# A change to a kernel

A Trainium2 kernel in raw Bass. Each change is traced through the code before it is run; then its result is given, and at the end why.

## The inputs

From the reference program:

~~~python
kernel_name = 'mk_xattn_ffn_d1_seqx_r4_72a2ea'
~~~

The reference program's inputs, by name, type and shape:

~~~text
x: float32 [32, 128, 256]
ctx_1024: float32 [32, 128, 256]
L0_xattn_igate_kernel: float32 [768, 4]
L0_xattn_igate_bias: float32 [4]
L0_xattn_fgate_kernel: float32 [768, 4]
L0_xattn_fgate_bias: float32 [4]
L0_xattn_outnorm_scale: float32 [256]
L0_ffn_router_w: float32 [8, 256]
L0_ffn_w1: float32 [8, 256, 1024]
L0_ffn_w2: float32 [8, 1024, 256]
~~~

## The kernel

This version passes the check below. Parts that the changes do not touch are left out, as marked.

~~~python
from contextlib import ExitStack
import numpy as np
import concourse.bass as bass
from concourse import mybir
ALU = mybir.AluOpType
ACT = mybir.ActivationFunctionType
AX = mybir.AxisListType
F32, F16, BF16, I32 = mybir.dt.float32, mybir.dt.float16, mybir.dt.bfloat16, mybir.dt.int32
P = 128
NB, S, D = 32, 128, 256
NH, DH = 4, 64
NE, HID = 8, 1024
G = 4
NG = NB // G
NT = NB * S
CK = D // P
MK = HID // P
R = G * NH
FG = 32
PARTS = 3
KP = 32 * (PARTS - 1) + 32
ROW = D + 4
REGION = NT + P
RING = 3
TILES = -(-(2 * NT // P + NE - 1) // RING) * RING
SPARE = NE * REGION
WSCALE = 16.0
W1, W2 = CK * HID, MK * D
EPS = 1e-5
NEG = -1e30
C_IDENT = 0
C_W8 = C_IDENT + P
C_EBASE = C_W8 + NE
C_THR = C_EBASE + NE
C_TILE = C_THR + NB
C_TOK = C_TILE + TILES
C_F32 = C_TOK + G
B_IDENT = 0
B_MASK = B_IDENT + P
B_SEL = B_MASK + 2 * P
B_HSEL = B_SEL + G * P
B_HMASK = B_HSEL + G * NH * P
B_TRI = B_HMASK + NH
B_ONES = B_TRI + P
C_BF = B_ONES + P
def after(eng, sem, value):
    if isinstance(value, int) and value <= 0:
        return
    eng.wait_ge(sem, value)
def apart(eng, sem):
    eng.sem_inc(sem, 1)
def build(nc, x, ctx_in, ig_k, ig_b, fg_k, fg_b, gamma, router_w, w1, w2, cf, cb, pad_rows, out):
    with ExitStack() as stack:
        def sb(name, shape, dt=F32):
            return stack.enter_context(nc.sbuf_tensor(name, shape, dt))
        def ps(name, shape, dt=F32):
            return stack.enter_context(nc.psum_tensor(name, shape, dt))
        def sem(name):
            return stack.enter_context(nc.semaphore(name))
        rows = nc.dram_tensor("rows", (SPARE + P, ROW), F32, kind="Internal").ap()
        wsplit = nc.dram_tensor("wsplit", (NE, P, 2 * (W1 + W2)), F16, kind="Internal").ap()
# ... lines 62 to 125 left out
        km1 = sb("km1", [P, G])
        km2 = sb("km2", [P, G])
        oh1 = sb("oh1", [P, G, NE])
        oh2 = sb("oh2", [P, G, NE])
        msk = sb("msk", [P, G, NE], F16)
        cum = sb("cum", [P, NE], F16)
        csum = sb("csum", [P, NE])
        sf = sb("sf", [P, 2, G])
        d21 = sb("d21", [P, G])
        e21 = sb("e21", [P, G])
        den = sb("den", [P, G])
        c1 = sb("c1", [P, G])
        c2 = sb("c2", [P, G])
        rb = sb("rb", [P, G, NE])
        a1 = sb("a1", [P, G, NE])
        a2 = sb("a2", [P, G, NE])
        slot = [sb(f"slot{p}", [P, 2, G], I32) for p in range(2)]
        tok = sb("tok", [P, G])
        wcv = [sb(f"wcv{p}", [P, 2 * (W1 + W2)], F16) for p in range(2)]
        wring = sb("wring", [P, RING, 2 * (W1 + W2)], F16)
        wst = [wring[:, p, :].bitcast(F32) for p in range(2)]
        te3 = xn2[:, :, :].rearrange("p r d -> p (r d)")[:, 0:NE * NB].rearrange("p (e j) -> p e j", e=NE)
        te = sb("te", [P, NE])
        ncnt = sb("ncnt", [P, NE])
        ctl = sb("ctl", [P, NE])
        wt = sb("wt", [P, NE])
        le, lw = (t[:, :, :].rearrange("p a n -> p (a n)")[:, 0:TILES * NE].rearrange("p (i e) -> p i e", e=NE)
                  for t in (dt_[0], ct[0]))
        idr = sb("idr", [P, TILES])
        etab = sb("etab", [P, TILES])
        adr = sb("adr", [P, TILES])
        ad2 = sb("ad2", [P, TILES])
        chg = sb("chg", [P, TILES])
        tab = sb("tab", [P, 3, TILES], I32)
        padr = sb("padr", [P, NE], I32)
        xrow = [sb(f"xrow{i}", [P, ROW]) for i in range(RING)]
        free = dt_[0][:, :, :].rearrange("p a n -> p (a n)")
        xT = [free[:, D * i:D * (i + 1)].bitcast(F16).rearrange("p (j n) -> p j n", j=2 * CK) for i in range(RING)]
        gf = [dt_[1][:, a, :] for a in range(2)]
        gh, gl = ([ct[0][:, i, :].bitcast(F16)[:, 4 * P * a:4 * P * (a + 1)].rearrange("p (m n) -> p m n", m=4)
                   for a in range(2)] for i in range(2))
        cw0 = sb("cwd", [P, 1])
        cw = [sb(f"cw{i}", [P, 1]) for i in range(RING)]
        yc = free[:, D * RING:D * (RING + 1)]
        yo = [ct[1][:, :, :].rearrange("p a n -> p (a n)")[:, D * i:D * (i + 1)] for i in range(RING)]
        dst = [sb(f"dst{i}", [P, 1], I32) for i in range(RING)]
        bank = [ps(f"bank{i}", [P, 512]) for i in range(8)]
        T0, T1, KE, KO, DE, DO, UB, SF = bank
        TB, KB, DB = [T0, T1], [KE, KO], [DE, DO]
        VB = [UB, KE, KO, UB]
        LG, RK = DE[:, 0:G * NE], DO[:, 0:G * NE]
        s_cst = sem("constants_loaded")
        s_cbf = sem("selectors_cast")
        s_prep = sem("prepared_by_vector")
        s_prepg = sem("prepared_by_pool")
        s_rwt = sem("router_transposed")
        s_rwc = sem("router_copied")
        s_x = [sem(f"x_loaded{p}") for p in range(2)]
        s_c = [sem(f"ctx_loaded{p}") for p in range(2)]
        s_xc = [sem(f"x_copied{p}") for p in range(2)]
        s_vc = sem("values_centred")
        s_wst = [sem(f"weights_loaded{p}") for p in range(2)]
        s_bn1 = sem("x_stats")
        s_mv1 = sem("x_mean_var")
        s_ve1 = sem("x_var_eps")
        s_rs1 = sem("x_rstd")
        s_xn = sem("x_normed")
        s_tq = sem("qk_transposed")
        s_qk = sem("qk_copied")
        s_gt = sem("gates_summed")
        s_vs = sem("ctx_summed")
        s_vm = sem("ctx_means")
        s_ga = sem("gate_abs")
        s_ge = sem("gate_exp")
        s_gl = sem("gate_log")
        s_gmn = sem("gate_min")
        s_gcs = sem("gate_cumsum")
        s_gi = sem("gate_input")
        s_ng = sem("gate_ng")
        s_gmx = sem("gate_cummax")
        s_gnm = sem("gate_neg_logd")
        s_pt = sem("gate_parts")
        s_gr = sem("gate_rests")
        s_mb = sem("gate_blocks")
        s_nT = sem("neg_logd_transposed")
        s_en = sem("neg_logd_exp")
        s_d = sem("logd_summed")
        s_dt = sem("decay_ready")
        s_kq = sem("kq_ready")
        s_ct = sem("scores_ready")
        s_pv = sem("pv_ready")
        s_u = sem("pv_copied")
        s_sq = sem("pv_squared")
        s_ss = sem("pv_sumsq")
        s_n = sem("normaliser_steps")
        s_hrs = sem("head_rstd")
        s_tt = sem("head_scaled")
        s_tg = sem("head_gamma")
        s_x1 = sem("x1_ready")
        s_x1o = [sem(f"x1_stored{p}") for p in range(2)]
        s_bn2 = sem("x1_stats")
# ... lines 227 to 237 left out
        s_km = sem("top_two_steps")
        s_sl = sem("slot_steps")
        s_sf = sem("slot_sums")
        s_cu = sem("count_steps")
        s_mt = sem("meta_steps")
        s_msk = sem("expert_masks")
        s_e21 = sem("router_exp")
        s_rank = sem("ranks_ready")
        s_slot = sem("slots_ready")
# ... lines 247 to 275 left out
        N_CST = 16 * (7 + 2 * G)
        N_PREP = 6
        def groups(eng, step):
            def group(g):
                return (g, g % 2, g // 2) if 0 <= g < NG else None
            for t in range(-2, 2):
                step(*(group(t + i) for i in (2, 1, 0, -1, -2)))
            with eng.Fori(1, NG // 2 - 1) as q:
                even = [(2 * q + 2 * i, 0, q + i) for i in (1, 0, -1)]
                odd = [(2 * q + 2 * i + 1, 1, q + i) for i in (1, 0, -1)]
                step(even[0], odd[1], even[1], odd[2], even[2])
                step(odd[0], even[0], odd[1], even[1], odd[2])
            for t in range(NG - 2, NG + 2):
                step(*(group(t + i) for i in (2, 1, 0, -1, -2)))
        def tiles(eng, tile):
            for i in range(RING):
                tile(i, i, 0)
            with eng.Fori(1, TILES // RING - 1) as it:
                for i in range(RING):
                    tile(RING * it + i, i, it)
            for i in range(RING):
                tile(TILES - RING + i, i, TILES // RING - 1)
        block = stack.enter_context(nc.Block())
        @block.sync
        def _(sp):
# ... lines 301 to 313 left out
            def load_x(g, p, q):
                after(sp, s_xn, G * (g - 1))
                apart(sp, s_apart["sp"])
                after(sp, s_xc[p], 16 * q)
                if isinstance(g, int) and g == 0:
                    return
                sp.dma_start(xt[p][:, :, :], x[bass.ds(g * G, G)].rearrange("b p d -> p b d")).then_inc(s_x[p], 16)
            def load_c(g, p, q):
                after(sp, s_tq, G * (g - 1))
                after(sp, s_vc, g - 1)
                sp.dma_start(ctn[p][:, :, :], ctx_in[bass.ds(g * G, G)].rearrange("b p d -> p b d")
                             ).then_inc(s_c[p], 16)
            def load_w(g, p, q):
                after(sp, s_wl1, g - 1)
                after(sp, s_wl2, g - 1)
                sp.dma_start(wst[p][:, 0:W1].rearrange("p (c n) -> p c n", c=CK),
                             w1[bass.ds(g, 1)].rearrange("o (c p) n -> p (o c) n", p=P)).then_inc(s_wst[p], 16)
                sp.dma_start(wst[p][:, W1:W1 + W2].rearrange("p (m n) -> p m n", m=MK),
                             w2[bass.ds(g, 1)].rearrange("o (m p) n -> p (o m) n", p=P)).then_inc(s_wst[p], 16)
            def copy_x(g, p, q):
                sp.wait_ge(s_x[p], 16 * (q + 1))
                apart(sp, s_apart["sp"])
                after(sp, s_xn2, G * (g - 1))
                apart(sp, s_apart["sp"])
                after(sp, s_x1o[p], 16 * q)
                sp.dma_start(x1[p][:, :, :], xt[p][:, :, :]).then_inc(s_xc[p], 16)
            def store_x1(g, p, q):
                sp.wait_ge(s_x1, g + 1)
                sp.dma_start(out[bass.ds(g * G * P, G * P), :].rearrange("(b p) d -> p b d", p=P),
                             x1[p][:, :, :]).then_inc(s_x1o[p], 16)
            def store_w(g, p, q):
                sp.wait_ge(s_wl1, g + 1)
                sp.wait_ge(s_wl2, g + 1)
                sp.dma_start(wsplit[bass.ds(g, 1)].rearrange("o p n -> (o p) n"), wcv[p][:, :]).then_inc(s_wo[p], 16)
            def step(k, n, t, m, l):
                if t:
                    copy_x(*t)
                if k:
                    load_c(*k)
                if n:
                    load_w(*n)
                if k:
                    load_x(*k)
                if m:
                    store_w(*m)
                    store_x1(*m)
# ... lines 360 to 364 left out
            for p in range(2):
                sp.wait_ge(s_sc[p], 16 * 2 * G * NG // 2)
                sp.wait_ge(s_wo[p], 16 * NG // 2)
            for e in range(NE):
                r = sp.value_load(padr[0:1, e:e + 1], min_val=e * REGION, max_val=e * REGION + NT)
# ... lines 370 to 372 left out
            def tile(i, k, it):
                after(sp, s_xtp, i - RING + 1)
                after(sp, s_cw, i - RING + 1)
                r = sp.value_load(tab[0:1, 1, bass.ds(i, 1)], min_val=0, max_val=SPARE)
                sp.dma_start(xrow[k][:, :], rows[bass.ds(r, P), :]).then_inc(s_xr[k], 16)
                after(sp, s_m2, 2 * (i - RING + 1))
                e = sp.value_load(tab[0:1, 0, bass.ds(i, 1)], min_val=0, max_val=NE - 1)
                need = sp.value_load(tab[0:1, 2, bass.ds(i, 1)], min_val=0, max_val=1)
                sp.dma_start(wring[:, k, :], wsplit[bass.ds(e, 1)].rearrange("o p n -> (o p) n"),
                             cond=need).then_inc(s_wr[k], 16)
            tiles(sp, tile)
            sp.wait_ge(s_sa, 16 * TILES)
        @block.tensor
        def _(pe):
            pe.wait_ge(s_cst, N_CST)
            for c in range(CK):
                mm = pe.transpose(SF[:, c * NE:(c + 1) * NE], rw[:, c * P:(c + 1) * P], ident[0:NE, 0:NE])
            mm.then_inc(s_rwt, 1)
            pe.wait_ge(s_rwc, 1)
            pe.wait_ge(s_prep, N_PREP + 1)
            pe.wait_ge(s_prepg, 3)
            def turn(g, p, q, b):
                pe.wait_ge(s_xn, G * g + b + 1)
                after(pe, s_qk, G * g + b - 1)
                if b < 2:
                    after(pe, s_rTc, 2 * (g - 3) + b + 1)
                if b == 0:
                    pe.wait_ge(s_c[p], 16 * (q + 1))
                for j in range(CK):
                    pe.transpose(TB[b % 2][:, j * P:(j + 1) * P], xn[:, b, j * P:(j + 1) * P], ident)
                for j in range(CK):
                    mm = pe.transpose(TB[b % 2][:, (CK + j) * P:(CK + j + 1) * P],
                                      ctn[p][:, b, j * P:(j + 1) * P], ident)
                mm.then_inc(s_tq, 1)
            def gates(g, p, q, b):
                pe.wait_ge(s_qk, G * g + b + 1)
                if b == 0:
                    after(pe, s_en, g)
                for j in range(2 * CK):
                    mm = pe.matmul(SF[0:FG + R, 0:P], gate_wb[:, j, b, :], qkT[p][:, b, j, :],
                                   start=(b == 0 and j == 0), stop=(b == G - 1 and j == 2 * CK - 1))
                mm.then_inc(s_gt, 1)
            def neg_logd_turn(g, p, q):
                pe.wait_ge(s_gnm, g + 1)
                after(pe, s_en, g)
                apart(pe, s_apart["pe"])
                pe.transpose(SF[:, 3 * P:3 * P + R], gnm[:, :], ident[0:R, 0:R]).then_inc(s_nT, 1)
            def logd(g, p, q, h):
                after(pe, s_dt, 2 * (2 * g + h))
                if h == 0:
                    after(pe, s_lgc, g - 1)
                    after(pe, s_sl, 3 * g - 5)
                    pe.wait_ge(s_mb, g + 1)
                    pe.wait_ge(s_pt, PARTS * (g + 1))
                for par in range(2):
                    for b2 in range(2):
                        b = 2 * h + b2
                        o = DB[par][:, b2 * 2 * P:(b2 + 1) * 2 * P]
                        hs = B_HSEL + (b * 2 + par) * 2 * P
                        pe.matmul(o, cbf[0:KP, B_SEL + b * P:B_SEL + (b + 1) * P],
                                  mblk[p][:, 2 * par:2 * par + 2, :], start=True, stop=False)
                        pe.matmul(o, parts[p][:, 0, :], cbf[0:KP, hs:hs + 2 * P], start=False, stop=False)
                        mm = pe.matmul(o, cbf[:, B_IDENT:B_IDENT + P], cbf[:, B_MASK:B_MASK + 2 * P],
                                       start=False, stop=True)
                    mm.then_inc(s_d, 1)
            def scores(g, p, q, h):
                after(pe, s_ct, 2 * (2 * g + h))
                if h == 0:
                    after(pe, s_u, G * g - 1)
                    after(pe, s_sq, G * g - 1)
                for b2 in range(2):
                    b = 2 * h + b2
                    for hp in range(2):
                        for par in range(2):
                            rows_ = slice(DH * par, DH * par + DH)
                            o = KB[par][:, (2 * b2 + hp) * P:(2 * b2 + hp + 1) * P]
                            mm = pe.matmul(o, qkT[p][rows_, b, CK + hp, :], qkT[p][rows_, b, hp, :],
                                           start=True, stop=True)
                mm.then_inc(s_kq, 1)
            def values(g, p, q, b):
                pe.wait_ge(s_ct, 2 * (2 * g + (b + 1) // 2 + 1) if b < 3 else 4 * (g + 1))
                if b == 0:
                    pe.wait_ge(s_vc, g + 1)
                if b in (0, 3):
                    after(pe, s_u, G * g + (1 if b else 0))
                    after(pe, s_sq, G * g + (1 if b else 0))
                for h4 in range(NH):
                    c0 = (2 * (b % 2) + h4 // 2) * P
                    mm = pe.matmul(VB[b][:, h4 * (DH + 1):(h4 + 1) * (DH + 1)],
                                   ct[b // 2][:, h4 % 2, c0:c0 + P], vt[p][:, b, h4, :],
                                   start=True, stop=True)
                mm.then_inc(s_pv, 1)
            def router_turn(g, p, q, h):
                pe.wait_ge(s_xn2, G * g + 2 * h + 2)
                after(pe, s_qk, G * (min(g + 3, NG) if isinstance(g, int) else g + 3))
                for b2 in range(2):
                    for j in range(CK):
                        mm = pe.transpose(TB[h][:, (2 * b2 + j) * P:(2 * b2 + j + 1) * P],
                                          xn2[:, 2 * h + b2, j * P:(j + 1) * P], ident)
                mm.then_inc(s_rt, 1)
            def logits(g, p, q):
                after(pe, s_dt, 4 * (min(g + 2, NG) if isinstance(g, int) else g + 2) - 1)
                for b in range(G):
                    pe.wait_ge(s_rTc, 2 * g + b // 2 + 1)
                    for j in range(CK):
                        mm = pe.matmul(LG[:, b * NE:(b + 1) * NE], rT[:, b, j, :], rwT[:, j, :],
                                       start=(j == 0), stop=(j == CK - 1))
                mm.then_inc(s_lg, 1)
            def ranks(g, p, q):
                pe.wait_ge(s_msk, g + 1)
                after(pe, s_dt, 4 * (min(g + 2, NG) if isinstance(g, int) else g + 2))
                after(pe, s_cu, 2 * g)
                pe.matmul(RK, tri_h[:, :], msk[:, :, :], start=True, stop=False, skip_group_check=True)
                for n in range(1, G):
                    pe.matmul(RK[:, n * NE:], ones_h[:, :], msk[:, 0:G - n, :], start=False,
                              stop=False, skip_group_check=True)
                for b in range(G):
                    mm = pe.matmul(RK[:, b * NE:(b + 1) * NE], ones_h[:, :], cum[:, :], start=False,
                                   stop=(b == G - 1), skip_group_check=True)
                mm.then_inc(s_rank, 1)
            def step(k, n, t, m, l):
                if n:
                    turn(*n, 0)
                    turn(*n, 1)
                if l:
                    ranks(*l)
                if n:
                    gates(*n, 0)
                    turn(*n, 2)
                    gates(*n, 1)
                    turn(*n, 3)
                    gates(*n, 2)
                    gates(*n, 3)
                if t:
                    for h in range(2):
                        logd(*t, h)
                        scores(*t, h)
                if m:
                    router_turn(*m, 0)
                    router_turn(*m, 1)
                if t:
                    values(*t, 0)
                    values(*t, 1)
                if m:
                    logits(*m)
                if t:
                    values(*t, 2)
                    values(*t, 3)
                if n:
                    neg_logd_turn(*n)
            groups(pe, step)
            pe.wait_ge(s_meta, NG)
            pe.matmul(T0[:, 0:NE], ones_h[:, :], cum[:, :], start=True, stop=True).then_inc(s_cnt, 1)
            XP, YP, HPS = SF, [KE, KO, UB], [DE, DO]
            xp = XP[:, 0:CK * P].bitcast(F16)
            def turn(i, k, it):
                pe.wait_ge(s_xr[k], 16 * (it + 1))
                after(pe, s_xtc, i)
                xr = xrow[k][:, :].bitcast(F16)
                for j in range(2 * CK):
                    mm = pe.transpose(xp[:, j * P:(j + 1) * P], xr[:, j * P:(j + 1) * P], ident_h[:, :])
                mm.then_inc(s_xtp, 1)
            def hidden(i, k, it, a):
                if a == 0:
                    pe.wait_ge(s_wr[k], 16 * (it + 1))
                    pe.wait_ge(s_xtc, i + 1)
                after(pe, s_gf, 2 * i + a - 1)
                after(pe, s_gh, 2 * i + a - 1)
                for m4 in range(4):
                    m = 4 * a + m4
                    o = HPS[a][:, m4 * P:(m4 + 1) * P]
                    for c in range(CK):
                        hi = wring[:, k, c * HID + m * P:c * HID + (m + 1) * P]
                        lo = wring[:, k, W1 + c * HID + m * P:W1 + c * HID + (m + 1) * P]
                        pe.matmul(o, hi, xT[k][:, c, :], start=(c == 0), stop=False)
                        pe.matmul(o, hi, xT[k][:, CK + c, :], start=False, stop=False)
                        mm = pe.matmul(o, lo, xT[k][:, c, :], start=False, stop=(c == CK - 1))
                mm.then_inc(s_h, 1)
            def output(i, k, a):
                pe.wait_ge(s_gh, 2 * i + a + 1)
                pe.wait_ge(s_glo, 2 * i + a + 1)
                if a == 0:
                    after(pe, s_yo, i - RING + 1)
                for m4 in range(4):
                    w = 2 * W1 + (4 * a + m4) * 2 * D
                    pe.matmul(YP[k][:, 0:2 * D], gh[a][:, m4, :], wring[:, k, w:w + 2 * D],
                              start=(a == 0 and m4 == 0), stop=False, skip_group_check=True)
                    mm = pe.matmul(YP[k][:, D:2 * D], gl[a][:, m4, :], wring[:, k, w:w + D],
                                   start=False, stop=(a == 1 and m4 == 3), skip_group_check=True)
                mm.then_inc(s_m2, 1)
            def tile(i, k, it):
                hidden(i, k, it, 0)
                if not (isinstance(i, int) and i == 0):
                    output(i - 1, (k - 1) % RING, 1)
                hidden(i, k, it, 1)
                if not (isinstance(i, int) and i == TILES - 1):
                    turn(i + 1, (k + 1) % RING, it + (k + 1) // RING)
                output(i, k, 0)
            pe.wait_ge(s_slot, 2 * NG)
            turn(0, 0, 0)
            tiles(pe, tile)
            output(TILES - 1, RING - 1, 1)
        @block.scalar
        def _(act):
            def turned(g, p, q, b):
                act.wait_ge(s_tq, G * g + b + 1)
                if b == 0:
                    after(act, s_kq, 2 * (g - 1))
                act.activation(qkT[p][:, b, :, :], TB[b % 2][:, :].rearrange("p (j n) -> p j n", j=2 * CK),
                               ACT.Copy).then_inc(s_qk, 1)
            def log_sigmoid(g, p, q):
                act.wait_ge(s_gt, G * (g + 1))
                after(act, s_gcs, g)
                act.activation(ga[:, :], SF[FG:FG + R, 0:P], ACT.Abs, bias=gate_b[FG:FG + R, :]).then_inc(s_ga, 1)
                act.wait_ge(s_ga, g + 1)
                act.activation(ge[:, :], ga[:, :], ACT.Exp, scale=-1.0).then_inc(s_ge, 1)
                act.wait_ge(s_ge, g + 1)
                act.activation(gl_[:, :], ge[:, :], ACT.Ln, bias=1.0).then_inc(s_gl, 1)
            def exp_neg_logd(g, p, q):
                act.wait_ge(s_nT, g + 1)
                after(act, s_n, 5 * (g - 1))
                act.activation(en[p][:, :], SF[:, 3 * P:3 * P + R], ACT.Exp).then_inc(s_en, 1)
            def decay(g, p, q, h):
                for par in range(2):
                    act.wait_ge(s_d, 2 * (2 * g + h) + par + 1)
                    after(act, s_ct, 2 * (2 * g + h - 2) + par + 1)
                    act.activation(dt_[h][:, par, :], DB[par][:, :], ACT.Exp).then_inc(s_dt, 1)
            def values(g, p, q, b):
                act.wait_ge(s_pv, G * g + b + 1)
                if b == 0:
                    after(act, s_tt, g)
                    after(act, s_n, 5 * g)
                    after(act, s_ss, g)
                hd = VB[b][:, 0:NH * (DH + 1)].rearrange("p (h d) -> p h d", h=NH)
                act.activation(u[:, NH * b:NH * (b + 1), :], hd, ACT.Copy).then_inc(s_u, 1)
                act.activation(sq[:, NH * b:NH * (b + 1), :], hd[:, :, 0:DH], ACT.Square).then_inc(s_sq, 1)
            def split_w1(g, p, q):
                act.wait_ge(s_wst[p], 32 * (q + 1))
                after(act, s_wo[p], 16 * q)
                act.activation(wcv[p][:, 0:W1], wst[p][:, 0:W1], ACT.Copy, scale=WSCALE).then_inc(s_wh1, 1)
            def scale_w2(g, p, q):
                act.activation(wst[p][:, W1:W1 + W2], wst[p][:, W1:W1 + W2], ACT.Copy, scale=WSCALE).then_inc(s_w16, 1)
            def split_w2(g, p, q):
                act.wait_ge(s_w16, g + 1)
                act.activation(wcv[p][:, 2 * W1:].rearrange("p (m k n) -> p m k n", m=MK, k=2)[:, :, 0, :],
                               wst[p][:, W1:W1 + W2].rearrange("p (m n) -> p m n", m=MK), ACT.Copy
                               ).then_inc(s_wh2, 1)
            def row_high(g, p, q):
                act.wait_ge(s_xn2, G * (g + 1))
                act.wait_ge(s_free, g + 1)
                act.activation(rowb[p][:, :, 0:D // 2].bitcast(F16), xn2[:, :, :], ACT.Copy).then_inc(s_hi, 1)
            def router_turned(g, p, q, h):
                act.wait_ge(s_rt, 2 * g + h + 1)
                if h == 0:
                    after(act, s_lg, g)
                act.activation(rT[:, 2 * h:2 * h + 2, :, :],
                               TB[h][:, :].rearrange("p (b j n) -> p b j n", b=2, j=CK),
                               ACT.Copy).then_inc(s_rTc, 1)
            def router_exp(g, p, q):
                act.wait_ge(s_rk, 10 * g + 8)
                after(act, s_meta, g)
                act.activation(e21[:, :], d21[:, :], ACT.Exp).then_inc(s_e21, 1)
            def step(k, n, t, m, l):
                if t:
                    split_w1(*t)
                if n:
                    for b in range(G):
                        turned(*n, b)
                if t:
                    decay(*t, 0)
                    scale_w2(*t)
                    decay(*t, 1)
                if n:
                    log_sigmoid(*n)
                if t:
                    split_w2(*t)
                if m:
                    row_high(*m)
                    router_turned(*m, 0)
                    router_turned(*m, 1)
                if t:
                    for b in range(G):
                        values(*t, b)
                if n:
                    exp_neg_logd(*n)
                if m:
                    router_exp(*m)
            act.wait_ge(s_cst, N_CST)
            groups(act, step)
            HPS, YP = [DE, DO], [KE, KO, UB]
            def gelu(i, a):
                act.wait_ge(s_h, 2 * i + a + 1)
                after(act, s_glo, 2 * i + a - 1)
                act.activation(gf[a], HPS[a][:, :], ACT.Gelu, scale=1.0 / WSCALE).then_inc(s_gf, 1)
                after(act, s_m2, 2 * i + a - 1)
                act.activation(gh[a][:, :, :], HPS[a][:, :].rearrange("p (m n) -> p m n", m=4), ACT.Gelu,
                               scale=1.0 / WSCALE).then_inc(s_gh, 1)
            def cross(i, k):
                act.wait_ge(s_m2, 2 * i + 2)
                act.wait_ge(s_cw, i + 1)
                after(act, s_yo, i)
                act.activation(yc, YP[k][:, D:2 * D], ACT.Copy, scale=cw[k][:, :]).then_inc(s_yc, 1)
            def tile(i, k, it):
                gelu(i, 0)
                if not (isinstance(i, int) and i == 0):
                    cross(i - 1, (k - 1) % RING)
                gelu(i, 1)
            act.wait_ge(s_ct, 4 * NG)
            tiles(act, tile)
            cross(TILES - 1, RING - 1)
        @block.vector
        def _(dve):
            for p in range(2):
                dve.memset(parts[p][:, :, :], 0.0).then_inc(s_prep, 1)
            dve.memset(cum[:, :], 0.0).then_inc(s_prep, 1)
            dve.memset(gate_wb[:, :, :, :], 0.0).then_inc(s_prep, 1)
            dve.wait_ge(s_cst, N_CST)
            dve.tensor_tensor(gate_w[:, CK:2 * CK, :, :], gate_w[:, CK:2 * CK, :, :],
                              gate_w[:, 2 * CK:3 * CK, :, :], ALU.add).then_inc(s_prep, 1)
            dve.wait_ge(s_prep, N_PREP - 1)
            for b in range(G):
                for i in range(2):
                    cp = dve.tensor_copy(gate_wb[:, :, b, FG * i + NH * b:FG * i + NH * (b + 1)],
                                         gate_w[:, 0:2 * CK, i, :])
            cp.then_inc(s_prep, 1)
            dve.tensor_copy(cbf[:, :], wring[:, RING - 1, :].bitcast(F32)[:, 0:C_BF]).then_inc(s_cbf, 1)
            dve.wait_ge(s_rwt, 1)
            dve.tensor_copy(rwT[:, :, :], SF[:, 0:CK * NE].rearrange("p (c e) -> p c e", c=CK)).then_inc(s_rwc, 1)
            dve.wait_ge(s_prep, N_PREP)
            w8 = cst[:, C_W8:C_W8 + NE].unsqueeze(1).to_broadcast([P, G, NE])
            def spread(t):
                return t[:, :].unsqueeze(2).to_broadcast([P, G, NE])
            def x_stats(g, p, q):
                dve.wait_ge(s_x[p], 16 * (q + 1))
                for b in range(G):
                    after(dve, s_mv1, G * (g - 1) + b + 1)
                    dve.bn_stats(st1[:, b, :], xt[p][:, b, :]).then_inc(s_bn1, 1)
                after(dve, s_xn, G * g)
                after(dve, s_ve1, g)
                for b in range(G):
                    dve.wait_ge(s_bn1, G * g + b + 1)
                    apart(dve, s_apart["dve"])
                    dve.bn_aggr(mv1[:, b, :], st1[:, b, :]).then_inc(s_mv1, 1)
            def x_norm(g, p, q):
                dve.wait_ge(s_rs1, g + 1)
                after(dve, s_tq, G * g)
                for b in range(G):
                    dve.tensor_scalar(xn[:, b, :], xt[p][:, b, :], mv1[:, b, 0:1], rs1[:, b:b + 1],
                                      ALU.subtract, ALU.mult).then_inc(s_xn, 1)
            def ctx_means(g, p, q):
                dve.wait_ge(s_c[p], 16 * (q + 1))
                after(dve, s_vm, g)
                dve.reduce_sum(vsum[:, :], ctn[p][:, :, :].rearrange("p b (h d) -> p (b h) d", h=NH), AX.X
                               ).then_inc(s_vs, 1)
                dve.wait_ge(s_vs, g + 1)
                after(dve, s_vc, g)
                dve.tensor_scalar(vmean[:, :], vsum[:, :], 1.0 / DH, None, ALU.mult).then_inc(s_vm, 1)
            def scores(g, p, q, h):
                dve.wait_ge(s_kq, 2 * g + h + 1)
                after(dve, s_pv, G * (g - 1) + 2 * h + 2)
                for par in range(2):
                    dve.wait_ge(s_dt, 2 * (2 * g + h) + par + 1)
                    dve.scalar_tensor_tensor(ct[h][:, par, :], KB[par][:, :], DH ** -0.5, dt_[h][:, par, :],
                                             ALU.mult, ALU.mult).then_inc(s_ct, 1)
            def x1_stats(g, p, q):
                dve.wait_ge(s_x1, g + 1)
                for b in range(G):
                    after(dve, s_mv2, G * (g - 1) + b + 1)
                    dve.bn_stats(st2[:, b, :], x1[p][:, b, :]).then_inc(s_bn2, 1)
                after(dve, s_xn2, G * g)
                after(dve, s_ve2, g)
                for b in range(G):
                    dve.wait_ge(s_bn2, G * g + b + 1)
                    apart(dve, s_apart["dve"])
                    dve.bn_aggr(mv2[:, b, :], st2[:, b, :]).then_inc(s_mv2, 1)
            def x1_norm(g, p, q):
                dve.wait_ge(s_rs2, g + 1)
                for b in range(G):
                    dve.tensor_scalar(xn2[:, b, :], x1[p][:, b, :], mv2[:, b, 0:1], rs2[:, b:b + 1],
                                      ALU.subtract, ALU.mult).then_inc(s_xn2, 1)
            def split_w1(g, p, q):
                dve.wait_ge(s_wh1, g + 1)
                dve.scalar_tensor_tensor(wcv[p][:, W1:2 * W1], wst[p][:, 0:W1], WSCALE, wcv[p][:, 0:W1],
                                         ALU.mult, ALU.subtract).then_inc(s_wl1, 1)
            def top_two(t, m):
                if m:
                    g = m[0]
                    dve.wait_ge(s_lg, g + 1)
                    after(dve, s_rk, 10 * g)
                    dve.tensor_copy(lg[:, :, :], LG.rearrange("p (b e) -> p b e", b=G)).then_inc(s_lgc, 1)
                if m:
                    dve.wait_ge(s_lgc, g + 1)
# ... lines 765 to 818 left out
            def gates_biased(g, p, q):
                dve.wait_ge(s_ga, g + 1)
                dve.tensor_scalar(gmn[:, :], SF[FG:FG + R, 0:P], gate_b[FG:FG + R, :], 0.0, ALU.add, ALU.min
                                  ).then_inc(s_gmn, 1)
                dve.tensor_scalar(gi[:, :], SF[0:R, 0:P], gate_b[0:R, :], -1.0, ALU.add, ALU.mult
                                  ).then_inc(s_gi, 1)
            def slots(g, p, q):
                dve.wait_ge(s_rank, g + 1)
                dve.wait_ge(s_rk, 10 * g + 10)
                dve.tensor_tensor(rb[:, :, :], RK.rearrange("p (b e) -> p b e", b=G),
                                  cst[:, C_EBASE:C_EBASE + NE].unsqueeze(1).to_broadcast([P, G, NE]),
                                  ALU.add).then_inc(s_sl, 1)
                dve.tensor_tensor(cum[:, :], cum[:, :], csum[:, :], ALU.add).then_inc(s_cu, 2)
                dve.wait_ge(s_e21, g + 1)
                dve.tensor_scalar(den[:, :], e21[:, :], 1.0, None, ALU.add).then_inc(s_mt, 1)
                dve.wait_ge(s_sl, 3 * g + 1)
                dve.tensor_tensor(a1[:, :, :], oh1[:, :, :], rb[:, :, :], ALU.mult).then_inc(s_sl, 1)
                dve.tensor_tensor(a2[:, :, :], oh2[:, :, :], rb[:, :, :], ALU.mult).then_inc(s_sl, 1)
                dve.wait_ge(s_mt, 5 * g + 1)
                dve.reciprocal(c1[:, :], den[:, :]).then_inc(s_mt, 1)
                dve.wait_ge(s_free, g + 1)
                dve.wait_ge(s_sl, 3 * g + 3)
                for k, a in enumerate((a1, a2)):
                    dve.reduce_sum(sf[:, k, :], a[:, :, :], AX.X).then_inc(s_sf, 1)
                dve.wait_ge(s_mt, 5 * g + 2)
                dve.tensor_tensor(c2[:, :], e21[:, :], c1[:, :], ALU.mult).then_inc(s_mt, 1)
                dve.wait_ge(s_sf, 2 * g + 2)
                dve.tensor_copy(slot[p][:, :, :], sf[:, :, :]).then_inc(s_slot, 2)
                dve.wait_ge(s_mt, 5 * g + 3)
                dve.tensor_tensor(den[:, :], c1[:, :], c2[:, :], ALU.subtract).then_inc(s_mt, 1)
                dve.tensor_scalar(rowb[p][:, :, D + 2], c2[:, :], 1.0 / WSCALE, None, ALU.mult)
                dve.tensor_scalar(rowb[p][:, :, D + 3], km1[:, :], -1.0, float(NE), ALU.mult, ALU.add)
                dve.tensor_copy(rowb[p][:, :, D].bitcast(I32), tok[:, :]).then_inc(s_mt, 1)
                dve.wait_ge(s_mt, 5 * g + 5)
                dve.tensor_scalar(tok[:, :], tok[:, :], float(G * P), None, ALU.add)
                dve.tensor_scalar(rowb[p][:, :, D + 1], den[:, :], 1.0 / WSCALE, None, ALU.mult
                                  ).then_inc(s_meta, 1)
            def scans(g, p, q):
                dve.wait_ge(s_gl, g + 1)
                dve.wait_ge(s_gmn, g + 1)
                dve.tensor_tensor_scan(gcs[:, :], gmn[:, :], gl_[:, :], 0.0, ALU.add, ALU.subtract).then_inc(s_gcs, 1)
                dve.wait_ge(s_gcs, g + 1)
                dve.wait_ge(s_gi, g + 1)
                dve.tensor_tensor(gm[:, 0, :], gi[:, :], gcs[:, :], ALU.add).then_inc(s_ng, 1)
                dve.wait_ge(s_ng, g + 1)
                dve.tensor_tensor_scan(gm[:, 1, :], gm[:, 0, :], gm[:, 0, :], 3e38, ALU.min, ALU.min).then_inc(s_gmx, 1)
                dve.wait_ge(s_gmx, g + 1)
                after(dve, s_nT, g)
                dve.tensor_tensor(gnm[:, :], gm[:, 1, :], gcs[:, :], ALU.subtract).then_inc(s_gnm, 1)
            def gate_parts(g, p, q):
                after(dve, s_d, 4 * (g - 1))
                dve.tensor_copy(parts[p][0:R, :, :], gm[:, :, :]).then_inc(s_pt, 1)
                dve.wait_ge(s_pt, PARTS * g + 1)
                dve.tensor_tensor(gr[:, :, :], gm[:, :, :], parts[p][0:R, :, :], ALU.subtract).then_inc(s_gr, 1)
                dve.wait_ge(s_gr, 3 * g + 1)
                dve.tensor_copy(parts[p][32:32 + R, :, :], gr[:, :, :]).then_inc(s_pt, 1)
                dve.tensor_copy(grb[:, :, :], gr[:, :, :]).then_inc(s_gr, 1)
                dve.wait_ge(s_gr, 3 * g + 2)
                dve.tensor_tensor(gr2[:, :, :], gr[:, :, :], grb[:, :, :], ALU.subtract).then_inc(s_gr, 1)
                dve.wait_ge(s_gr, 3 * g + 3)
                dve.tensor_copy(parts[p][64:64 + R, :, :], gr2[:, :, :]).then_inc(s_pt, 1)
                dve.wait_ge(s_pt, PARTS * (g + 1))
                dve.tensor_tensor(mblk[p][:, :, :], parts[p][:, 1:2, :].to_broadcast([KP, NH, P]),
                                  cbf[0:KP, B_HMASK:B_HMASK + NH].unsqueeze(2).to_broadcast([KP, NH, P]),
                                  ALU.mult).then_inc(s_mb, 1)
            def head_norm(g, p, q):
                dve.wait_ge(s_hrs, g + 1)
                after(dve, s_rt, 2 * g)
                after(dve, s_hi, g)
                after(dve, s_lo, g)
                dve.tensor_tensor(hn, u[:, :, 0:DH], hrs[:, :].unsqueeze(2).to_broadcast([P, R, DH]),
                                  ALU.mult).then_inc(s_tt, 1)
                dve.wait_ge(s_tt, g + 1)
                dve.tensor_tensor(xn2[:, :, :], xn2[:, :, :], gam[:, :].unsqueeze(1).to_broadcast([P, G, D]),
                                  ALU.mult).then_inc(s_tg, 1)
            def step(k, n, t, m, l):
                if l:
                    slots(*l)
                if k:
                    x_stats(*k)
                if m:
                    head_norm(*m)
                if n:
                    ctx_means(*n)
                if t:
                    split_w1(*t)
                if m:
                    x1_stats(*m)
                if t:
                    scores(*t, 0)
                if m:
                    x1_norm(*m)
                if t:
                    scores(*t, 1)
                if n:
                    gates_biased(*n)
                    scans(*n)
                if k:
                    x_norm(*k)
                if n:
                    gate_parts(*n)
                top_two(t, m)
            dve.tensor_copy(ident_h[:, :], ident)
            dve.wait_ge(s_cbf, 1)
            dve.tensor_copy(tri_h[:, :], cbf[:, B_TRI:B_TRI + P])
            dve.tensor_copy(tok[:, :], cst[:, C_TOK:C_TOK + G])
            dve.tensor_copy(ones_h[:, :], cbf[:, B_ONES:B_ONES + P]).then_inc(s_prep, 1)
            groups(dve, step)
            step = [0]
            def link(ins):
                step[0] += 1
                ins.then_inc(s_tb, 1)
                dve.wait_ge(s_tb, step[0])
            i_b = cst[:, C_TILE:C_TILE + TILES]
            dve.wait_ge(s_cnt, 1)
            dve.wait_ge(s_lo, NG)
            link(dve.tensor_copy(ncnt[:, :], T0[:, 0:NE]))
            link(dve.tensor_tensor(te3[:, :, :], ncnt[:, :].unsqueeze(2).to_broadcast([P, NE, NB]),
                                   cst[:, C_THR:C_THR + NB].unsqueeze(1).to_broadcast([P, NE, NB]), ALU.is_gt))
            link(dve.reduce_sum(te[:, :], te3[:, :, :], AX.X))
            link(dve.tensor_tensor_scan(ctl[:, :], te[:, :], te[:, :], 0.0, ALU.add, ALU.bypass))
            link(dve.tensor_scalar(wt[:, :], te[:, :], -1.0, float(REGION // P), ALU.mult, ALU.add))
            link(dve.tensor_tensor(le[:, :, :], i_b.unsqueeze(2).to_broadcast([P, TILES, NE]),
                                   ctl[:, :].unsqueeze(1).to_broadcast([P, TILES, NE]), ALU.is_ge))
            link(dve.reduce_sum(idr[:, :], le[:, :, :], AX.X))
            link(dve.tensor_scalar(etab[:, :], idr[:, :], float(NE - 1), None, ALU.min))
            link(dve.tensor_tensor(lw[:, :, :], le[:, :, :], wt[:, :].unsqueeze(1).to_broadcast([P, TILES, NE]),
                                   ALU.mult))
            link(dve.reduce_sum(adr[:, :], lw[:, :, :], AX.X))
            link(dve.tensor_tensor(ad2[:, :], adr[:, :], i_b, ALU.add))
            link(dve.tensor_scalar(adr[:, :], ad2[:, :], float(SPARE // P), float(P), ALU.min, ALU.mult))
            link(dve.memset(chg[:, 0:RING], 1.0))
            link(dve.tensor_tensor(chg[:, RING:TILES], etab[:, RING:TILES], etab[:, 0:TILES - RING], ALU.not_equal))
            link(dve.tensor_copy(tab[:, 0, :], etab[:, :]))
            link(dve.tensor_copy(tab[:, 1, :], adr[:, :]))
            link(dve.tensor_copy(tab[:, 2, :], chg[:, :]))
            dve.tensor_tensor(padr[:, :], ncnt[:, :], cst[:, C_EBASE:C_EBASE + NE], ALU.add).then_inc(s_tab, 1)
            YP = [KE, KO, UB]
            xp = SF[:, 0:CK * P].bitcast(F16)
            def copies(i, k, it):
                dve.wait_ge(s_xtp, i + 1)
                after(dve, s_h, 2 * (i - RING + 1))
                dve.tensor_copy(xT[k], xp.rearrange("p (j n) -> p j n", j=2 * CK)).then_inc(s_xtc, 1)
                after(dve, s_yo, i - RING + 1)
                after(dve, s_yc, i - RING + 1)
                after(dve, s_cw, i)
                dve.tensor_scalar(cw0[:, :], xrow[k][:, D + 3:D + 4], etab[:, bass.ds(i, 1)],
                                  xrow[k][:, D + 1:D + 2], ALU.is_equal, ALU.mult).then_inc(s_cw0, 1)
# ... lines 967 to 970 left out
            def low(i, a):
                dve.wait_ge(s_gf, 2 * i + a + 1)
                dve.wait_ge(s_gh, 2 * i + a + 1)
                after(dve, s_m2, 2 * i + a - 1)
                dve.tensor_tensor(gl[a][:, :, :], gf[a].rearrange("p (m n) -> p m n", m=4),
                                  gh[a][:, :, :], ALU.subtract).then_inc(s_glo, 1)
            def sum_up(i, k):
                dve.wait_ge(s_yc, i + 1)
                after(dve, s_sa, 16 * (i - RING + 1))
                dve.scalar_tensor_tensor(yo[k], YP[k][:, 0:D], cw[k][:, 0:1], yc, ALU.mult, ALU.add
                                         ).then_inc(s_yo, 1)
            def tile(i, k, it):
                low(i, 0)
                if not (isinstance(i, int) and i == 0):
                    sum_up(i - 1, (k - 1) % RING)
                if not (isinstance(i, int) and i == TILES - 1):
                    copies(i + 1, (k + 1) % RING, it + (k + 1) // RING)
                low(i, 1)
# ... lines 989 to 992 left out
        def _(pool):
# ... lines 994 to 999 left out
            def x_rstd(g, p, q):
                pool.wait_ge(s_mv1, G * (g + 1))
                after(pool, s_rs1, g)
                apart(pool, s_apart["pool"])
                pool.tensor_scalar(ve1[:, :], mv1[:, :, 1], EPS, None, ALU.add).then_inc(s_ve1, 1)
                pool.wait_ge(s_ve1, g + 1)
                after(pool, s_xn, G * g)
                pool.tensor_tensor(rs1[:, :], ve1[:, :], mhalf[:, 0:G], ALU.pow).then_inc(s_rs1, 1)
            def centre(g, p, q):
                pool.wait_ge(s_vm, g + 1)
                pool.wait_ge(s_c[p], 16 * (q + 1))
                after(pool, s_pv, G * (g - 1))
                pool.tensor_tensor(vt[p][:, :, :, 0:DH].rearrange("p b h d -> p (b h) d"),
                                   ctn[p][:, :, :].rearrange("p b (h d) -> p (b h) d", h=NH),
                                   vmean[:, :].unsqueeze(2).to_broadcast([P, R, DH]),
                                   ALU.subtract).then_inc(s_vc, 1)
            def head_rstd(g, p, q):
                pool.wait_ge(s_n, 5 * g + 5)
                after(pool, s_tt, g)
                pool.tensor_tensor(hrs[:, :], hv[:, :], mhalf[:, :], ALU.pow).then_inc(s_hrs, 1)
            def residual(g, p, q):
                pool.wait_ge(s_tg, g + 1)
                pool.wait_ge(s_xc[p], 16 * (q + 1))
                pool.tensor_tensor(x1[p][:, :, :], x1[p][:, :, :], xn2[:, :, :], ALU.add).then_inc(s_x1, 1)
            def x1_rstd(g, p, q):
                pool.wait_ge(s_mv2, G * (g + 1))
                after(pool, s_rs2, g)
                apart(pool, s_apart["pool"])
                pool.tensor_scalar(ve2[:, :], mv2[:, :, 1], EPS, None, ALU.add).then_inc(s_ve2, 1)
                pool.wait_ge(s_ve2, g + 1)
                after(pool, s_xn2, G * g)
                pool.tensor_tensor(rs2[:, :], ve2[:, :], mhalf[:, 0:G], ALU.pow).then_inc(s_rs2, 1)
            def split_w2(g, p, q):
                pool.wait_ge(s_wh2, g + 1)
                v = wcv[p][:, 2 * W1:].rearrange("p (m k n) -> p m k n", m=MK, k=2)
                pool.tensor_tensor(v[:, :, 1, :], wst[p][:, W1:W1 + W2].rearrange("p (m n) -> p m n", m=MK),
                                   v[:, :, 0, :], ALU.subtract).then_inc(s_wl2, 1)
            def row_low(g, p, q):
                pool.wait_ge(s_hi, g + 1)
                pool.tensor_tensor(rowb[p][:, :, D // 2:D].bitcast(F16), xn2[:, :, :],
                                   rowb[p][:, :, 0:D // 2].bitcast(F16), ALU.subtract).then_inc(s_lo, 1)
            def scatter(g, p, q, half):
                if half == 0:
                    pool.wait_ge(s_lo, g + 1)
                    pool.wait_ge(s_meta, g + 1)
                    pool.wait_ge(s_slot, 2 * (g + 1))
                    apart(pool, s_apart["pool"])
                for b in (0, 1) if half == 0 else (2, 3):
                    for k in range(2):
                        pool.indirect_dma_start(
                            out=rows[:, :], out_offset=bass.IndirectOffsetOnAxis(ap=slot[p][:, k, b:b + 1], axis=0),
                            in_=rowb[p][:, b, :], in_offset=None).then_inc(s_sc[p], 16)
            def scattered(g, p, q):
                pool.wait_ge(s_sc[p], 16 * 2 * G * (q + 1))
                pool.sem_inc(s_free, 1)
            def step(k, n, t, m, l):
                if k:
                    x_rstd(*k)
                if m:
                    residual(*m)
                if n:
                    centre(*n)
                if m:
                    x1_rstd(*m)
                if l:
                    scatter(*l, 0)
                    scatter(*l, 1)
                if m:
                    row_low(*m)
                if t:
                    split_w2(*t)
                    head_rstd(*t)
                if l:
                    scattered(*l)
            groups(pool, step)
            for p in range(2):
                pool.wait_ge(s_x1o[p], 16 * NG // 2)
            pool.wait_ge(s_init, 32)
            def tile(i, k, it):
                pool.wait_ge(s_yo, i + 1)
                pool.wait_ge(s_cw, i + 1)
                after(pool, s_sa, 16 * i)
                apart(pool, s_apart["pool"])
                pool.indirect_dma_start(
                    out=out[:, :], out_offset=bass.IndirectOffsetOnAxis(ap=dst[k][:, 0:1], axis=0),
                    in_=yo[k], in_offset=None, compute_op=ALU.add).then_inc(s_sa, 16)
# ... lines 1086 to 1113 left out
_INS = ["x", "ctx_1024", "L0_xattn_igate_kernel", "L0_xattn_igate_bias", "L0_xattn_fgate_kernel",
        "L0_xattn_fgate_bias", "L0_xattn_outnorm_scale", "L0_ffn_router_w", "L0_ffn_w1", "L0_ffn_w2"]
def kernel(**inputs):
# ... lines 1117 to 1122 left out
    for name, a in named:
        arrays[f"in_{name}"] = a
        args.append(nc.dram_tensor(f"in_{name}", a.shape, mybir.dt.from_np(a.dtype), kind="ExternalInput").ap())
    out = nc.dram_tensor("out", (NT + P, D), F32, kind="ExternalOutput").ap()
# ... lines 1127 to 1130 left out
~~~

## The check

Each version is built for the chip and then run in the instruction-level simulator with its race detector on. The run must end, and the outputs must be finite and agree with the reference within bounds. A version can fail by a data race, a semaphore race, a deadlock, NaN or inf, wrong values, a read of memory that it has not written, or a refusal by the build. The simulator fills memory that was never written with NaN and refuses most reads of bytes that still belong to an earlier tile.

## Change 1, to the kernel above

~~~diff
--- before.py
+++ after.py
@@ -494,15 +494,14 @@
                 if n:
                     turn(*n, 0)
                     turn(*n, 1)
-                if l:
-                    ranks(*l)
-                if n:
                     gates(*n, 0)
                     turn(*n, 2)
                     gates(*n, 1)
                     turn(*n, 3)
                     gates(*n, 2)
                     gates(*n, 3)
+                if l:
+                    ranks(*l)
                 if t:
                     for h in range(2):
                         logd(*t, h)
@@ -638,6 +637,8 @@
                 if n:
                     for b in range(G):
                         turned(*n, b)
+                if l:
+                    router_exp(*l)
                 if t:
                     decay(*t, 0)
                     scale_w2(*t)
@@ -655,8 +656,6 @@
                         values(*t, b)
                 if n:
                     exp_neg_logd(*n)
-                if m:
-                    router_exp(*m)
             act.wait_ge(s_cst, N_CST)
             groups(act, step)
             HPS, YP = [DE, DO], [KE, KO, UB]
@@ -892,8 +891,6 @@
                 dve.tensor_tensor(xn2[:, :, :], xn2[:, :, :], gam[:, :].unsqueeze(1).to_broadcast([P, G, D]),
                                   ALU.mult).then_inc(s_tg, 1)
             def step(k, n, t, m, l):
-                if l:
-                    slots(*l)
                 if k:
                     x_stats(*k)
                 if m:
@@ -901,18 +898,20 @@
                 if n:
                     ctx_means(*n)
                 if t:
-                    split_w1(*t)
+                    scores(*t, 0)
+                if l:
+                    slots(*l)
                 if m:
                     x1_stats(*m)
                 if t:
-                    scores(*t, 0)
+                    scores(*t, 1)
                 if m:
                     x1_norm(*m)
-                if t:
-                    scores(*t, 1)
                 if n:
                     gates_biased(*n)
                     scans(*n)
+                if t:
+                    split_w1(*t)
                 if k:
                     x_norm(*k)
                 if n:
~~~

### Trace

1. The hunks, in order.
- PE `step`: `ranks(*l)` moves from between `turn(*n, 1)` and `gates(*n, 0)` to after `gates(*n, 3)`. It touches `RK` (bank `DO`), `s_msk`, `s_dt`, `s_cu`, `s_rank`.
- ACT `step`: `router_exp` moves from the end (on `m`) to after `turned` (on `l`). It touches `d21`, `e21`, `s_rk`, `s_meta`, `s_e21`.
- DVE `step`: `slots(*l)` moves from first place to after `scores(*t, 0)`. It touches `RK`, `rb`, `cum`, `e21`, `rowb`, `slot`, `s_sl`, `s_cu`, `s_mt`, `s_sf`, `s_slot`, `s_meta`.
- DVE `step`: `scores(*t, 1)` goes before `x1_norm(*m)`, and `split_w1(*t)` goes behind `scans(*n)`. They touch `ct[1]`, `wcv[p]`, `wst[p]`, `s_ct`, `s_wl1`.

2. Roles and trips. `groups` passes `group(t + i) for i in (2, 1, 0, -1, -2)`. In the prologue t = -2..1, so `l` is None throughout. The loop's first trip, q = 1, calls `step` with `even[0]`=4, `odd[1]`=3, `even[1]`=2, `odd[2]`=1, `even[2]`=0. That is the first step with an `l`: k=4, n=3, t=2, m=1, l=0.

3. PE `ranks(0)` in its new place. Its waits are `s_msk` >= 1, `s_dt` >= 4*2 = 8, and `s_cu` >= 0. Groups 0 and 1 give `s_dt` = 8 in earlier steps. The increment of `s_msk` lies in left-out lines (`top_two`); for group 0 the call `top_two(t, m)` ran in the t=1 step on DVE. It was already needed at the old place, and the gates before it wait on `s_qk`, which ACT `turned` supplies at the head of its step. `gates` writes `SF` and `ranks` writes `DO`, so the two do not share a bank. No cycle is seen here.

4. ACT `router_exp(0)` at t=2. It waits `s_rk` >= 8, from the left-out part of `top_two`; whether `top_two` also waits on `s_e21` is not visible. `after(act, s_meta, g)` with g=0 asks for 0. For l=4 it asks for `s_meta` >= 4, which `slots(3)` gives in the DVE step before. The printed lines close this move: `slots(0)` waits `s_e21` >= 1, and `router_exp(0)` stands in front of `decay(2, 0)`.

5. Does `slots` behind `scores(*t, 0)` still get issued? DVE at t=2 runs `x_stats(4)`, `head_norm(1)`, `ctx_means(3)`, then `scores(2, 0)`, whose first line is `dve.wait_ge(s_kq, 2 * g + h + 1)`, i.e. `s_kq` >= 5. The producer is PE `scores`, one `mm.then_inc(s_kq, 1)` per half, so groups 0 and 1 give 4. The fifth comes only from PE `scores(2, 0)`.

6. What precedes PE `scores(2, 0)`? The loop `logd(*t, h)` then `scores(*t, h)` puts `logd(2, 0)` in front. With h == 0 it has `after(pe, s_sl, 3 * g - 5)`, i.e. `s_sl` >= 1. The value is an expression in q, so `after` emits the wait. This wait holds the overwrite of `DO` until `RK` has been read.

7. Who raises `s_sl`? `slots` does it three times: after writing `rb`, `a1` and `a2`. Could the left-out `top_two` also raise it? `slots` itself waits `3 * g + 1` after the first and `3 * g + 3` after the third, which fixes three per group, all printed in `slots`. So `s_sl` = 0 before `slots(0)`, and the wait for 1 is for the `rb` add of `slots(0)`.

8. The ring closes. DVE `scores(2, 0)` waits for PE `scores(2, 0)`; that stands behind PE `logd(2, 0)`; that waits for DVE `slots(0)`; and that now stands behind DVE `scores(2, 0)`. Each engine has one instruction stream, and a wait in it holds the instructions behind it. Before the change `slots(*l)` was first in the DVE step and needed only `ranks(*l)` and `router_exp`, so the ring was open.

9. Does any other engine break it? ACT reaches `decay(2, 0)` and waits `s_d` >= 9, which `logd(2, 0)` would give. Pool `scatter(0, ...)` waits `s_meta` >= 1 and `s_slot` >= 2, both from `slots(0)`. SP raises neither `s_kq` nor `s_sl`. Nothing outside the ring supplies a count.

10. Remaining moves. `scores(*t, 1)` before `x1_norm(*m)` keeps its waits on `s_kq` and `s_dt`. `split_w1(*t)` keeps `s_wh1` >= g+1; SP `store_w(g)` waits `s_wl1` >= g+1 one step later, so the later place only delays it.

11. Weighing. The ring of steps 5 to 8 does not depend on timing and is met at the first loop trip, before any output of the routed part exists. The visible accesses ahead of it keep their waits. The forecast is that PE, DVE, ACT and Pool stop for ever at t=2.

Verdict before the run: it deadlocks (chance of passing: 2 in 100).

### Result

The version deadlocked.

~~~text
DeadlockException: Deadlock detected!
simulate(): machine quiescent with 5 timeline(s) still parked — deadlock:
  Core 0: PE waits for DVE, DVE waits for PE.
  The program has branches, so an instruction said to be still to come may never run.
  Core 0: PE is stuck at I-1277 (EventSemaphore, just before kernel.py:432): slot_steps (Sem167) is 0 and must be >= 1. DVE I-3829 (TensorTensor, kernel.py:827) would add 1, but comes 6 instructions after I-5666, where DVE is stuck; 17 more instructions would add to it.
  Core 0: DVE is stuck at I-5666 (FusedRegOps, just before kernel.py:734): kq_ready (Sem141) is 4 and must be >= 5. PE I-1305 (Matmult, kernel.py:449) would add 1, but comes 23 instructions after I-1277, where PE is stuck; 7 more instructions would add to it.
  Core 0: ACT is stuck at I-5645 (FusedRegOps, just before kernel.py:598): logd_summed (Sem139) is 8 and must be >= 9. PE I-1286 (Matmult, kernel.py:435) would add 1, but comes 7 instructions after I-1277, where PE is stuck; 15 more instructions would add to it.
  Core 0: PL is stuck at I-5132 (RegisterAlu, just before kernel.py:1027): x1_mean_var (Sem155) is 4 and must be >= 8. DVE I-3899 (BNStatsAggregate, kernel.py:746) would add 1, but comes 41 instructions after I-5666, where DVE is stuck; 19 more instructions would add to it.
  Core 0: SP is stuck at I-181 (EventSemaphore, just before kernel.py:339): x1_normed (Sem158) is 4 and must be >= 8. DVE I-3928 (TensorScalarPtr, kernel.py:750) would add 1, but comes 56 instructions after I-5666, where DVE is stuck; 19 more instructions would add to it.
~~~

## Trying a fix

Step 8 found this ring. PE at line 432 sees slot_steps at 0 and needs 1, from `slots(0)`; DVE at line 734 sees kq_ready at 4 and needs 5, from PE `scores(2, 0)`. The repair must put `slots(*l)` before DVE `scores(*t, 0)`; the wait guarding `RK` stays.

~~~diff
--- before.py
+++ after.py
@@ -898,8 +898,8 @@
                 if n:
                     ctx_means(*n)
-                if t:
-                    scores(*t, 0)
                 if l:
                     slots(*l)
+                if t:
+                    scores(*t, 0)
                 if m:
                     x1_stats(*m)
~~~

`slots(0)` then needs only `ranks(0)`, which follows `gates(3, 3)`, and `router_exp(0)`, which follows `turned(3, 3)`; neither needs a score of group 2. Its `s_sl` increment releases `logd(2, 0)`, and the fifth `s_kq` follows. `slots` still stands behind `x_stats`, `head_norm` and `ctx_means`, and no count changes. The risk is a wait or a buffer reuse in the left-out part of `top_two`; `slots(l)` still precedes the next `top_two`, so it looks small. Chance of passing: 87 in 100.

The patched version passed the check.

The run confirms that the order `slots(*l)` before `scores(*t, 0)` ends the deadlock, though on a chip it was not run. It cures the fault and keeps the other moves, but gives up placing `slots` behind the first scores. "must put" is too strong: by the printed counts, moving just the `rb` add with its waits ahead would open this ring too, since `logd(2, 0)` needs one increment of `s_sl`; that was not run. "needs only" omits `s_rk` >= 10 and `s_free` >= 1. The forecast's remark on `top_two` guesses at left-out lines.

## Why change 1 failed

The deciding rule is from the code: a wait holds the later instructions of its engine's stream. The same wait on `s_sl` stood in `logd` before the change; `slots` in first place in the DVE step protected it. A chip would hang too: the Trainium skill's page on debugging hangs lists an unsatisfiable set of semaphore waits as a cause.

The trace in hindsight. The forecast was right; steps 5 to 8 decided it.

Step 8 is false in "needed only `ranks(*l)` and `router_exp`": `slots` also waits `s_rk` >= 10g+10 and `s_free` >= g+1. The ring is unaffected.

Step 11's "PE, DVE, ACT and Pool stop" is short by one: five timelines park, SP included, at `copy_x(3)`.

Step 9 lists `scatter(0, ...)`, but Pool parks earlier, at `x1_rstd(1)`. Its ACT count holds.

Steps 3 and 4 rested partly on the left-out `top_two`; the first run shows that PE and ACT got past those waits, and the patched version ran to the end with both moves in place.

To carry over. When a consumer block is moved behind another wait on its engine, list the semaphores it raises and check whether the producer of that wait first waits for one of them, directly or through another engine, with the counts of the first trip in which the block runs.
